# A change to a kernel

A Trainium2 kernel in raw Bass for eight cores. Each change is traced through the code before it is run; then its result is given, and at the end why.

## The inputs

From the reference program:

~~~python
kernel_name = 'mk_sandwich_d1_jaxref_1024_ee7b4f'
~~~

The reference program's inputs, by name, type and shape, before any split over the cores:

~~~text
L0_attn_x: float32 [8, 2048, 1024]
L0_attn_wq: float32 [1024, 1024]
L0_attn_wk: float32 [1024, 1024]
L0_attn_wv: float32 [1024, 1024]
L0_attn_wgq: float32 [1024, 512]
L0_attn_wgk: float32 [1024, 512]
L0_attn_wgv: float32 [1024, 512]
L0_attn_r_out_w: float32 [512, 1024]
L0_attn_gate_local_w: float32 [16, 64]
L0_attn_gate_remote_w: float32 [16, 64]
L0_attn_w_out: float32 [1024, 1024]
L0_ffn_packed_weight: int32 [262144]
L0_ffn_weight_scale: float32 [1]
L0_ffn_bias: float32 [1024]
~~~

## The kernel

This version passes the check below. Parts that the changes do not touch are left out, as marked.

~~~python
import contextlib
import numpy as np
import concourse.bass as bass
import concourse.mybir as mybir
from concourse.bass_utils import run_bass_kernel_spmd
from concourse.alu_op_type import AluOpType as OP
F32 = mybir.dt.float32
BF16 = mybir.dt.bfloat16
I32 = mybir.dt.int32
AF = mybir.ActivationFunctionType
AX = mybir.AxisListType.X
S = 2048
D = 1024
# ... lines 14 to 18 left out
NUNIT = 24
def projection(i):
    return i if i < 8 else i + 4
class Count:
    def __init__(self, sem):
        self.sem = sem
# ... lines 25 to 29 left out
def build_program():
# ... lines 31 to 41 left out
    wout_h = hbm_in("wout", [128, 8, 1024])
# ... lines 43 to 61 left out
    sb = lambda name, shape, dt=F32: es.enter_context(nc.sbuf_tensor(name, shape, dt))
    sem = lambda name: es.enter_context(nc.semaphore(name))
    def generation(*tensors):
        with contextlib.ExitStack() as g:
            return [g.enter_context(nc.sbuf_tensor(*t)) for t in tensors]
# ... lines 67 to 70 left out
    with es:
        ident = sb("identt", [128, 128])
        wg_s = sb("wgs", [128, 8, 32])
        pooled = sb("pooled", [128, 8, 64])
        gkbd = sb("gkbd", [128, 4, 128])
        gvbd = sb("gvbd", [128, 4, 128])
        stage = [sb(f"stage{i}", [128, 512]) for i in range(4)]
        gtmp = sb("gtmp", [128, 32])
        gr_tm = sb("grtm", [128, 16])
        sm = sb("small", [128, 128])
        col = lambda i, n=1: sm[:, i:i + n]
# ... lines 82 to 109 left out
        w_raw, w_sum = (wr0, wr1), (wt0, wt1)
# ... lines 111 to 130 left out
        x_ring, h_tm, vB12 = (xr0, xr1, xr2, xr3), (ht0, ht1), v_sum[3]
        lpT, lp, rst, grT = (lpT0, lpT1), (lp0, lp1), (rst0, rst1), (grT0, grT1)
        xs, mix, remg, z = (xs0, xs1), (mx0, mx1), (rm0, rm1), (z0, z1)
        (U1, U2, U3), (bias_bc, upper, lower, lmask) = region(
            "RU", 1536,
            [(f"U{i}", [128, 512], F32) for i in range(1, 4)],
            [("biasbc", [128, D], F32), ("uppers", [128, 128], I32), ("lowers", [128, 128], F32),
             ("lmasks", [128, 2, 64], F32)])
        ppS = es.enter_context(nc.psum_tensor("ppS", [128, 4, 512], F32))
        psum = [ppS[:, i] for i in range(4)]
        psum += [es.enter_context(nc.psum_tensor(f"pp{i}", [128, 512], F32))[:] for i in range(4, 8)]
# ... lines 142 to 148 left out
        ws_col, eps = col(126), col(127)
# ... lines 150 to 152 left out
        d_id, d_small, d_gw = sem("d_id"), sem("d_small"), sem("d_gw")
        d_x = [sem(f"d_x{i}") for i in range(4)]
        d_wl = [sem(f"d_wl{i}") for i in range(2)]
        d_wr = [sem(f"d_wr{i}") for i in range(2)]
# ... lines 157 to 169 left out
        d_wo = sem("d_wo")
        p_hT, p_gp, p_gkv, p_m = sem("p_hT"), sem("p_gp"), sem("p_gkv"), sem("p_m")
        p_1, p_2, p_3, p_4, p_5, p_6, p_7 = [sem(f"p_{i}") for i in range(1, 8)]
# ... lines 173 to 175 left out
        a_ln, a_rs1, a_hT, a_gp = sem("a_ln"), sem("a_rs1"), sem("a_hT"), sem("a_gp")
        a_u1, a_u2, a_u3, a_c21 = sem("a_u1"), sem("a_u2"), sem("a_u3"), sem("a_c21")
        a_gkv, a_m, a_le, a_lpT, a_grT = (sem("a_gkv"), sem("a_m"), sem("a_le"), sem("a_lpT"),
                                          sem("a_grT"))
# ... lines 180 to 187 stand in the diff
        v_ls, v_lp, v_gr, v_rm = sem("v_ls"), sem("v_lp"), sem("v_gr"), sem("v_rm")
        v_nm, v_p2, v_r, v_mix = sem("v_nm"), sem("v_p2"), sem("v_r"), sem("v_mix")
# ... lines 190 to 200 left out
        def sync_program(E):
            def load_x(t):
                if t >= 4:
                    E.wait_ge(v_h, t - 3)
                E.dma_start(out=x_ring[t % 4][:], in_=x_h[128 * t:128 * (t + 1), :]
                            ).then_inc(d_x[t % 4], 16)
# ... lines 207 to 216 stand in the diff
                                "p c (k n) -> p c k n", n=128)
                            ).then_inc((d_wr if right else d_wl)[slot], 16)
            def load_vB(n, t):
                E.dma_start(out=t[:], in_=wv_h[n]).then_inc(d_vB[n], 16)
            load_x(0)
# ... lines 222 to 257 stand in the diff
            E.dma_start(out=wgv_s[:], in_=wgv_h).then_inc(d_wg, 16)
            E.wait_ge(p_gkv, 2)
            E.dma_start(out=wgqT_s[:], in_=wgqT_h).then_inc(d_wm, 16)
            E.dma_start(out=rout_s[:], in_=rout_h).then_inc(d_wm, 16)
            E.wait_ge(p_3, NUNIT)
            E.wait_ge(v_c11, NUNIT)
            E.wait_ge(v_c22, NUNIT)
            E.wait_ge(v_c12, NUNIT)
# ... lines 266 to 269 left out
            E.dma_start(out=bias_bc[:], in_=bass.AP(bias_h.tensor, 0, [[0, 128], [1, D]])
# ... lines 271 to 276 left out
            for i in range(4):
                E.wait_ge(d_st[i], 16 * (NUNIT + 2))
            for c in range(4):
# ... lines 280 to 288 stand in the diff
                E.dma_start(out=v_ring[T % 4][:], in_=v_d[T]).then_inc(d_v[T % 4], 16)
# ... lines 290 to 296 left out
            def store_rem(bk):
                for mp in range(4):
                    n = 4 * bk + mp
                    E.wait_ge(v_rm, n + 1)
                    E.dma_start(out=rem_d[2 * bk:2 * bk + 2, :, 256 * mp:256 * (mp + 1)
                                          ].rearrange("t p n -> p t n"),
                                in_=rst[n % 2][:]).then_inc(d_rs[n % 2], 16)
            def spread_gates(bk):
# ... lines 305 to 310 left out
                for hp in range(2):
                    E.dma_start(out=grb[bk % 2][64 * hp:64 * hp + 64],
                                in_=bass.AP(gr_d.tensor, 4096 * bk + 1024 * hp,
# ... lines 314 to 316 left out
            for bk in range(8):
                if 1 <= bk < 7:
                    store_rem(bk - 1)
# ... lines 320 to 325 stand in the diff
                        load_k(T)
# ... lines 327 to 374 left out
        def tensor_program(E):
            def transpose_h(t):
                E.wait_ge(v_h, t + 1)
                if t:
                    E.wait_ge(a_hT, 2 * t)
                for half in range(2):
                    for r in range(4):
                        c = 4 * half + r
                        i = E.matmul(psum[6 + half][:, 128 * r:128 * (r + 1)],
                                     h_tm[t % 2][:, 128 * c:128 * (c + 1)], ident[:],
                                     is_transpose=True, start=True, stop=True)
                    i.then_inc(p_hT, 1)
            def factors(u, p):
                P, r = divmod(u, 12)
                block = lambda tb, kh: hfm[:, 2 * P + tb, 4 * kh:4 * kh + 4]
# ... lines 390 to 397 left out
            def wait_weights(u, p):
# ... lines 399 to 408 left out
                if p in (1, 2):
                    E.wait_ge(d_wl[i % 2], 16 * (i // 2 + 1))
                elif p == 3:
                    E.wait_ge(d_wr[i % 2], 16 * (i // 2 + 1))
                else:
                    E.wait_ge(g_t, 4 * i + {5: 1, 6: 2, 7: 3, 4: 4}[p])
            def product(u, p, bank, start, done):
                wait_weights(u, p)
                a, b = factors(u, p)
                r = u % 12
                for k in range(4):
                    if r >= 8:
                        j = r - 8
                        i = E.matmul(bank, a[:, k, 128 * j:128 * (j + 1)], b[:, k],
                                     start=start and k == 0, stop=(k == 3),
                                     skip_group_check=True)
                    else:
                        i = E.matmul(bank, b[:, k], a[:, k], start=start and k == 0,
                                     stop=(k == 3), skip_group_check=True)
                i.then_inc(done, 1)
            def piece(u, p, bank, j, done):
# ... lines 430 to 433 left out
                                 stop=(j == 3 and k == 3), skip_group_check=True)
# ... lines 435 to 475 stand in the diff
                E.wait_ge(a_hT, 2 * j + 2)
                for n in range(2):
                    if j == 0:
                        E.wait_ge(d_wl[n], 16)
                    piece(n, 1, bank_x(n), j, p_1)
                    if n == 0 and j < 3:
                        transpose_h(j + 1)
                    piece(n, 2, bank_z(n), j, p_2)
            for t in range(4, 8):
                transpose_h(t)
            def latents():
                E.wait_ge(d_wg, 32)
                E.wait_ge(v_pool, 16)
                E.wait_ge(a_hT, 32)
                for bank, w in ((6, wgk_s), (7, wgv_s)):
                    for c in range(4):
                        for k in range(8):
                            i = E.matmul(psum[bank][:, 64 * c:64 * c + 64],
# ... lines 494 to 496 left out
            def fold():
                E.wait_ge(d_wm, 32)
                E.wait_ge(a_gkv, 4)
                for ib in range(8):
                    if ib >= 2:
                        E.wait_ge(a_m, ib - 1)
                    for c in range(4):
                        i = E.matmul(psum[4 + ib % 2][:, 128 * c:128 * (c + 1)],
                                     wgqT_s[:, c, 128 * ib:128 * (ib + 1)], gkbd[:, c],
                                     start=True, stop=True)
                    i.then_inc(p_m, 1)
            def folded_values(c):
# ... lines 509 to 523 stand in the diff
            E.wait_ge(v_c11, NUNIT)
            fold()
            def latent_scores(t):
# ... lines 527 to 530 left out
                for k in range(8):
                    h = hfm[:, t // 4, k, 128 * (t % 4):128 * (t % 4) + 128]
# ... lines 533 to 542 stand in the diff
                bk = t // 2
# ... lines 544 to 546 left out
                for c, rows in enumerate(chunks(bk)):
                    i = E.matmul(psum[5][0:rows, 128 * c:128 * (c + 1)],
# ... lines 549 to 554 left out
                E.matmul(psum[3][0:16, 0:128], gr_tm[:], ident[:],
                         is_transpose=True, start=True, stop=True).then_inc(p_grT, 1)
            def remote(bk, mp):
                n = 4 * bk + mp
                if mp == 0:
                    E.wait_ge(a_lpT, 2 * bk + 2)
                if n >= 2:
                    E.wait_ge(v_rm, n - 1)
                bank = psum[6 + n % 2]
                rows = chunks(bk)
                for ml in range(2):
                    out = bank[:].rearrange("p (t m n) -> p t m n", t=2, m=2)[:, :, ml]
                    for c, r in enumerate(rows):
                        m = 2 * mp + ml
                        i = E.matmul(out, Gp[0:r, c, 128 * m:128 * (m + 1)], lpT[bk % 2][0:r, c],
                                     start=(c == 0), stop=(c == len(rows) - 1))
                i.then_inc(p_r, 1)
            E.wait_ge(a_m, 8)
# ... lines 573 to 587 stand in the diff
                t, q = divmod(d, ND)
                if d:
                    E.wait_ge(a_exp, 4 * d)
                else:
                    E.wait_ge(a_gp, 8)
# ... lines 593 to 619 left out
            def values(d):
# ... lines 621 to 628 left out
                elif d % 2 == 0:
                    E.wait_ge(v_mix, d // 2)
                for pair in range(2):
# ... lines 632 to 634 left out
                    for term in range(max(0, 1 - t), 3 if t >= 2 else 2):
                        for hi in range(2):
# ... lines 637 to 639 left out
                            i = E.matmul(psum[5][64 * hi:64 * hi + 64,
# ... lines 641 to 646 left out
            def out_proj(w, half, *ks):
                for k in ks:
                    if k == 0:
                        E.wait_ge(v_mix, 2 * w + 1)
# ... lines 651 to 657 stand in the diff
                    wo = (wo_b if k >= 4 else wo_a)[:, k % 4, 512 * half:512 * (half + 1)]
                    i = E.matmul(psum[6], mix[w % 2][:, k], wo, start=(k == 0), stop=(k == 7))
                    if k == 7:
                        i.then_inc(p_w, 1)
            def transpose_k(e, half):
# ... lines 663 to 668 left out
                for r in range(4):
                    c = 4 * half + r
                    i = E.matmul(psum[7][:, 128 * r:128 * (r + 1)], u[:, 128 * c:128 * (c + 1)],
                                 ident[:], is_transpose=True, start=True, stop=True)
                i.then_inc(p_kT, 1)
            def ffn(f, half):
# ... lines 675 to 679 left out
                for ic in range(8):
                    i = E.matmul(psum[7], kT[:, ic], tern[:, ic, 512 * half:512 * (half + 1)],
# ... lines 682 to 712 left out
        def vector_program(E):
            step = Count(v_step)
            def chained(instr):
                E.wait_ge(v_step, step.inc(instr))
# ... lines 717 to 721 left out
            E.memset(eps, 1.0e-5).then_inc(v_eps, 1)
# ... lines 723 to 725 left out
            E.memset(gvbd[:], 0.0).then_inc(v_zero, 1)
            def statistics(t):
                xr = x_ring[t % 4]
                E.wait_ge(d_x[t % 4], 16 * (t // 4 + 1))
                if t:
                    E.wait_ge(v_var1, t)
                bn(0, xr, 0)
                bn(0, xr, 1).then_inc(v_st1, 1)
            def variance(t):
# ... lines 735 to 737 left out
                aggregate(0).then_inc(v_var1, 1)
            def normalise(t):
                E.wait_ge(a_rs1, t + 1)
                chained(E.scalar_tensor_tensor(col(c_nb), col(c_mv), -1.0, col(c_rs), OP.mult,
                                               OP.mult))
                if t >= 2:
                    E.wait_ge(p_hT, 2 * (t - 1))
                E.tensor_scalar(h_tm[t % 2][:], x_ring[t % 4][:], col(c_rs), col(c_nb), OP.mult,
                                OP.add).then_inc(v_h, 1)
            def ln1(t):
                statistics(t)
                variance(t)
                normalise(t)
            def pool(t):
                E.wait_ge(a_hT, 2 * t + 2)
                j = t % 4
# ... lines 754 to 780 stand in the diff
                    E.wait_ge(a_hT, 2 * (8 * P + 4 + j) + 2)
                    if P:
                        E.wait_ge(p_7 if n == 3 else p_5, 12)
                    a21 = hfm[:, 2 * P + 1, 0:4, cols]
                    if n == 1:
                        E.tensor_tensor(h_sum[0][:, :, cols], a21, hfm[:, 2 * P + 1, 4:8, cols], OP.add
                                        ).then_inc(v_s1, 1)
                    else:
                        E.tensor_tensor(h_sum[2][:, :, cols], hfm[:, 2 * P, 0:4, cols], a21, OP.subtract
                                        ).then_inc(v_s3, 1)
            def scale(u):
                return 0.125 if u % 12 < 4 else 1.0
            def block_11(u):
                E.wait_ge(p_2, u + 1)
                E.wait_ge(a_u1, u + 1)
                if u:
                    E.wait_ge(d_st[0], 16 * u)
                E.scalar_tensor_tensor(stage[0][:], psum[3 if u == 1 else 4], scale(u), U1[:],
                                       OP.mult, OP.add).then_inc(v_c11, 1)
            def block_22(u):
                E.wait_ge(p_5, u + 1)
                E.wait_ge(a_u3, u + 1)
                if u:
                    E.wait_ge(d_st[2], 16 * u)
                E.scalar_tensor_tensor(stage[2][:], psum[2 + u % 2], scale(u), U3[:],
                                       OP.mult, OP.add).then_inc(v_c22, 1)
            def block_12(u):
                E.wait_ge(p_3, u + 1)
                E.wait_ge(a_u2, u + 1)
                if u:
                    E.wait_ge(d_st[3], 16 * u)
                E.scalar_tensor_tensor(stage[3][:], psum[2 + u % 2], scale(u), U2[:],
                                       OP.mult, OP.add).then_inc(v_c12, 1)
            statistics(0)
            for t in range(8):
                variance(t)
# ... lines 817 to 845 stand in the diff
            def unpack(n):
# ... lines 847 to 852 left out
            E.wait_ge(p_3, NUNIT)
            E.tensor_copy(MW[:, :, 0:32], wg_s[:]).then_inc(v_wgc, 1)
            E.wait_ge(d_small, 80)
            chained(E.tensor_scalar(ws_col, ws_col, 1.0 / 127.0, None, OP.mult))
            def latent_shift(t):
                bk, b = t // 2, t % 2
                o, w = off(bk), width(bk)
# ... lines 860 to 866 stand in the diff
                chained(E.reduce_max(col(c_mx, 8), every.rearrange("p (n h) -> p h n", h=8), axis=AX))
                if t >= 2:
                    E.wait_ge(p_lpT, t - 1)
                E.tensor_tensor(lp[b][:, 0:w].rearrange("p (n h) -> p n h", h=8),
                                every.rearrange("p (n h) -> p n h", h=8),
                                bass.AP(sm, c_mx, [[128, 128], [0, w // 8], [1, 8]]),
                                OP.subtract).then_inc(v_ls, 1)
            def latent_norm(t):
# ... lines 875 to 877 left out
                chained(E.tensor_scalar(gtmp[:], gtmp[:], 1.0, None, OP.add))
                E.reciprocal(gl_s[:, t], gtmp[:, 16:32])
                if t:
                    E.wait_ge(p_grT, t)
                E.reciprocal(gr_tm[:], gtmp[:, 0:16]).then_inc(v_gr, 1)
                probs = lp[b][:, 0:w]
                chained(E.reduce_sum(col(c_sum, 8), probs.rearrange("p (n h) -> p h n", h=8), axis=AX))
                chained(E.reciprocal(col(c_sum, 8), col(c_sum, 8)))
                view = probs.rearrange("p (n h) -> p n h", h=8)
                E.tensor_tensor(view, view, bass.AP(sm, c_sum, [[128, 128], [0, w // 8], [1, 8]]),
                                OP.mult).then_inc(v_lp, 1)
            def gate_remote(bk, mp):
                n = 4 * bk + mp
                E.wait_ge(p_r, n + 1)
                if mp == 0:
                    E.wait_ge(d_grb[bk % 2], 32 * (bk // 2 + 1))
                if n >= 2:
                    E.wait_ge(d_rs[n % 2], 16 * (n // 2))
                E.tensor_tensor(rst[n % 2][:],
                                psum[6 + n % 2].rearrange("p (t n) -> p t n", t=2),
                                grb[bk % 2][:, :, 256 * mp:256 * (mp + 1)], OP.mult
                                ).then_inc(v_rm, 1)
            for t in range(NT):
                latent_shift(t)
                latent_norm(t)
                if t < 4:
# ... lines 904 to 910 stand in the diff
                t = d // ND
                heads = ppS[:, 2 * pair:2 * pair + 2]
                every = bass.AP(upper, 0, [[128, 128], [0, 2], [1, 128]])
                oldest = heads[:, :, 0:128] if t >= 2 else bass.AP(sm, 88, [[128, 128], [0, 2],
                                                                            [0, 128]])
                E.wait_ge(p_sc, 4 * d + 2 * pair + 2)
                chained(E.copy_predicated(heads[:, :, 256:384], every, oldest))
                E.reduce_max(col(c_nm + 4 * (d % 2) + 2 * pair, 2),
                             heads[:, :, 128 if t else 256:384], axis=AX, negate=True
                             ).then_inc(v_nm, 1)
            def factor(d):
# ... lines 922 to 926 left out
                chained(E.reciprocal(col(c, 4), col(c_l + 4 * (d % 2), 4)))
                E.tensor_tensor(col(c, 4), col(c, 4), gl_s[:, t, 4 * q:4 * q + 4], OP.mult
                                ).then_inc(v_r, 1)
            def newest(d, pair):
                E.wait_ge(a_pt, 2 * d + pair + 1)
                E.wait_ge(p_pv, d)
                E.tensor_tensor(P2[pair][:], PT[pair][:, :, 1],
                                bass.AP(lower, 0, [[128, 128], [0, 2], [1, 128]]), OP.mult
# ... lines 935 to 945 left out
            def residual(e):
# ... lines 947 to 952 left out
                E.scalar_tensor_tensor(y1[e % 3][:], ao[e % 2][:], col(c_rs + 1), xs[e % 2][:],
                                       OP.mult, OP.add).then_inc(v_y1, 1)
# ... lines 955 to 959 left out
            def quantize(e):
# ... lines 961 to 966 left out
                E.tensor_scalar(u[:], u[:], col(c_s), MAGIC, OP.mult, OP.add).then_inc(v_k, 1)
                E.tensor_scalar(col(c_fsc + e % 2), col(c_d), ws_col, None, OP.mult)
            def ffn_out(f, half):
# ... lines 970 to 973 left out
                E.scalar_tensor_tensor(z[f % 2][:, hs], psum[7], col(c_fsc + f % 2),
                                       bias_bc[:, hs], OP.mult, OP.add).then_inc(v_z, 1)
            for d in range(ND * (NT + 4)):
# ... lines 977 to 1025 left out
                if t == 0:
                    gate_remote(6 + q // 2, 2 * (q % 2))
                    gate_remote(6 + q // 2, 2 * (q % 2) + 1)
        def scalar_program(E):
            lns = Count(a_ln)
            def rsqrt(c, done):
                E.wait_ge(a_ln, lns.inc(E.activation(col(c_rs + c), col(c_mv + 2 * c + 1), AF.Ln,
                                                     bias=eps)))
                E.activation(col(c_rs + c), col(c_rs + c), AF.Exp, scale=-0.5).then_inc(done, 1)
            def rs1(t):
                E.wait_ge(v_var1, t + 1)
                if t:
                    E.wait_ge(v_h, t)
                rsqrt(0, a_rs1)
            def hT_out(t):
                for half in range(2):
                    E.wait_ge(p_hT, 2 * t + half + 1)
                    E.copy(hfm[:, t // 4, 4 * half:4 * half + 4, 128 * (t % 4):128 * (t % 4) + 128],
                           psum[6 + half][:].rearrange("p (k n) -> p k n", n=128)
                           ).then_inc(a_hT, 1)
            def scale(u):
                return 0.125 if u % 12 < 4 else 1.0
            def partial(u, out, done, taken, freed):
# ... lines 1049 to 1060 stand in the diff
                E.wait_ge(done, u + 1)
                if r >= 8:
                    out = v_d[8 * P + 4 * rows + r - 8, :, 512 * half:512 * (half + 1)]
                    src = stage[n][:]
                else:
                    tb = 2 * P + rows
                    out = (k_d if r >= 4 else q_d)[4 * tb:4 * tb + 4, :, 4 * half + r % 4
                                                   ].rearrange("t p n -> p t n")
                    src = stage[n][:].rearrange("p (t n) -> p t n", n=128)
                E.dma_start(out=out, in_=src).then_inc(d_st[n], 16)
            E.wait_ge(v_eps, 1)
# ... lines 1072 to 1106 stand in the diff
                    E.wait_ge(p_gkv, j + 1)
                    for hp in range(2):
                        rows = slice(64 * hp, 64 * hp + 64)
                        E.activation(dst[rows, :, 64 * hp:64 * hp + 64],
                                     psum[6 + j][rows, 0:256].rearrange("p (c n) -> p c n", n=64),
                                     AF.Copy, scale=1.0 / 32.0).then_inc(a_gkv, 1)
            def fold_out():
                for ib in range(8):
                    E.wait_ge(p_m, ib + 1)
                    E.copy(MW[:, ib, 32:544].rearrange("p (n h) -> p h n", h=8),
                           psum[4 + ib % 2][:].rearrange("p (h n) -> p h n", n=64)
                           ).then_inc(a_m, 1)
            def folded_values_out(c):
                for half in range(2):
# ... lines 1121 to 1132 stand in the diff
            store(NUNIT - 1, 3, v_c12)
            fold_out()
            def latent_exp(t):
                w = width(t // 2)
                E.wait_ge(v_ls, t + 1)
                E.activation(gtmp[:], gtmp[:], AF.Exp, scale=-1.0).then_inc(a_le, 1)
                E.activation(lp[t % 2][:, 0:w], lp[t % 2][:, 0:w], AF.Exp, scale=0.125
                             ).then_inc(a_le, 1)
            def latents_T_out(t):
# ... lines 1142 to 1148 left out
                if full:
                    i = E.copy(dst[:, 0:full, 128 * b:128 * b + 128],
                               psum[5][:, 0:128 * full].rearrange("p (c n) -> p c n", n=128))
                if full < len(rows):
                    i = E.copy(dst[0:64, full, 128 * b:128 * b + 128],
                               psum[5][0:64, 128 * full:128 * full + 128])
                i.then_inc(a_lpT, 1)
                E.wait_ge(p_grT, t + 1)
                if bk >= 2:
                    E.wait_ge(d_gr[bk % 2], 16 * (bk // 2))
# ... lines 1159 to 1166 stand in the diff
            def exps(d, pair):
                n = 256 if d >= ND else 128
                for hi in range(2):
# ... lines 1170 to 1173 left out
                    E.activation(Pb[d % 2][:, j, 256 - n:256], ppS[:, j, 384 - n:384],
                                 AF.Exp, bias=col(c_nm + 4 * (d % 2) + j),
                                 accum_out=col(c_l + 4 * (d % 2) + j)).then_inc(a_exp, 1)
            def p_out(d, pair):
# ... lines 1178 to 1180 left out
                src = psum[4].rearrange("p (h s n) -> p h s n", s=2, n=128)
                if d >= ND:
                    E.copy(PT[pair][:], src).then_inc(a_pt, 1)
                else:
                    E.copy(PT[pair][:, :, 1], src[:, :, 1]).then_inc(a_pt, 1)
            def attn_out(w, half):
# ... lines 1187 to 1189 left out
                E.copy(ao[w % 2][:, 512 * half:512 * (half + 1)], psum[6]).then_inc(a_ao, 1)
# ... lines 1191 to 1197 left out
            for d in range(ND * (NT + 4)):
# ... lines 1199 to 1221 left out
                if q == 1 and third:
# ... lines 1223 to 1225 left out
                    E.activation(yo[g % 2][:], z[g % 2][:], AF.Identity, scale=col(c_rs + 3),
                                 bias=col(c_nb + 3)).then_inc(a_n4, 1)
# ... lines 1228 to 1234 left out
        def gpsimd_program(E):
            def weight_sums(i):
                slot = i % 2
                b11, b21, b12, b22 = [w_raw[slot][:, c] for c in range(4)]
                t1, t2, t3, t4 = [w_sum[slot][:, c] for c in range(4)]
                E.wait_ge(d_wl[slot], 16 * (i // 2 + 1))
                E.wait_ge(d_wr[slot], 16 * (i // 2 + 1))
                if i >= 2:
                    E.wait_ge(p_3, projection(i - 2) + 1)
# ... lines 1244 to 1248 left out
                E.tensor_tensor(t4, b21, t2, OP.subtract).then_inc(g_t, 1)
            def value_weight_sums():
# ... lines 1251 to 1256 stand in the diff
                E.wait_ge(g_tv, 1)
                E.tensor_tensor(t2, vB22[:], t1, OP.subtract).then_inc(g_tv, 1)
                E.tensor_tensor(t3, vB22[:], vB12[:], OP.subtract).then_inc(g_tv, 1)
                E.wait_ge(g_tv, 3)
                E.tensor_tensor(t4, vB21[:], t2, OP.subtract).then_inc(g_tv, 1)
            def sums(P):
                for j in range(4):
                    cols = slice(128 * j, 128 * (j + 1))
                    E.wait_ge(v_s1, 4 * P + j + 1)
                    if P:
                        E.wait_ge(p_6, 12)
                    E.tensor_tensor(h_sum[1][:, :, cols], h_sum[0][:, :, cols], hfm[:, 2 * P, 0:4, cols],
                                    OP.subtract).then_inc(g_s2, 1)
                for j in range(4):
                    cols = slice(128 * j, 128 * (j + 1))
                    E.wait_ge(g_s2, 4 * P + j + 1)
                    if P:
                        E.wait_ge(p_3, 12)
                    E.tensor_tensor(h_sum[3][:, :, cols], hfm[:, 2 * P, 4:8, cols], h_sum[1][:, :, cols],
                                    OP.subtract).then_inc(g_s4, 1)
            def unpack(n):
# ... lines 1278 to 1280 left out
                if n == 0:
                    E.wait_ge(p_3, NUNIT)
# ... lines 1283 to 1291 stand in the diff
            weight_sums(8)
            weight_sums(9)
            sums(1)
# ... lines 1295 to 1298 left out
            for d in range(ND * (NT + 4)):
                t, q = divmod(d, ND)
                n = 256 if t else 128
                if d < NSLOT:
                    E.wait_ge(v_r, d + 1)
                    for j in range(4):
                        i = E.tensor_scalar(Pb[d % 2][:, j, 256 - n:256], Pb[d % 2][:, j, 256 - n:256],
                                            col(c_r + 4 * (d % 2) + j), None, OP.mult)
# ... lines 1307 to 1382 left out
~~~

## The check

Each version is built for the chip and then run in the instruction-level simulator with its race detector on. The run must end, and the outputs must be finite and agree with the reference within bounds. A version can fail by a data race, a semaphore race, a deadlock, NaN or inf, wrong values, a read of memory that it has not written, or a refusal by the build. The simulator fills memory that was never written with NaN and refuses most reads of bytes that still belong to an earlier tile.

## Change 1, to the kernel above

~~~diff
--- before.py
+++ after.py
@@ -180,8 +180,8 @@
         a_exp, a_pt, a_ao, a_rs2 = sem("a_exp"), sem("a_pt"), sem("a_ao"), sem("a_rs2")
         a_rs3, a_kT, a_rs4, a_n4 = sem("a_rs3"), sem("a_kT"), sem("a_rs4"), sem("a_n4")
         v_st1 = sem("v_st1")
-        v_step, v_var1, v_h, v_pool, v_wg = (sem("v_step"), sem("v_var1"), sem("v_h"),
-                                             sem("v_pool"), sem("v_wg"))
+        v_step, v_var1, v_h, v_pool = sem("v_step"), sem("v_var1"), sem("v_h"), sem("v_pool")
+        v_gl, v_gr2 = sem("v_gl"), sem("v_gr2")
         v_eps, v_zero, v_wgc = sem("v_eps"), sem("v_zero"), sem("v_wgc")
         v_c11, v_c22, v_c12, v_s1, v_s3 = (sem("v_c11"), sem("v_c22"), sem("v_c12"), sem("v_s1"),
                                            sem("v_s3"))
@@ -207,10 +207,10 @@
             def load_w(i, right):
                 m, slot = i % 4, i % 2
                 if i >= 2:
-                    E.wait_ge(p_3, projection(i - 2) + 1)
+                    E.wait_ge(p_3 if right else p_2, projection(i - 2) + 1)
                     E.wait_ge(g_t, 4 * (i - 2) + 4)
                     if i < 6:
-                        E.wait_ge(v_wg, i - 1)
+                        E.wait_ge(v_gr2 if right else v_gl, i - 1)
                 E.dma_start(out=w_raw[slot][:, 2 * right:2 * right + 2],
                             in_=(wk_h if i // 4 % 2 else wq_h)[m][:, 2 * right:2 * right + 2
                                                                    ].rearrange(
@@ -222,36 +222,42 @@
             E.dma_start(out=ident[:], in_=ident_h).then_inc(d_id, 16)
             load_w(0, 0)
             load_x(1)
+            load_x(2)
             load_w(1, 0)
-            load_x(2)
             load_x(3)
+            load_x(4)
+            load_x(5)
             load_w(0, 1)
-            for t in range(4, 8):
-                load_x(t)
-            load_w(1, 1)
+            load_x(6)
+            load_x(7)
             E.dma_start(out=gwl_s[:], in_=bass.AP(gwl_h.tensor, 0, [[0, 128], [1, D]])
                         ).then_inc(d_gw, 16)
             E.dma_start(out=gwr_s[:], in_=bass.AP(gwr_h.tensor, 0, [[0, 128], [1, D]])
                         ).then_inc(d_gw, 16)
+            load_w(1, 1)
             E.dma_start(out=ws_col, in_=bass.AP(ws_h.tensor, 0, [[0, 128], [1, 1]])
                         ).then_inc(d_small, 16)
             for t in range(8, 12):
                 load_x(t)
+            load_w(2, 0)
             load_vB(1, vB21)
             load_vB(3, vB22)
-            for i in range(2, 8):
+            load_w(3, 0)
+            load_w(2, 1)
+            load_w(4, 0)
+            load_x(12)
+            load_w(3, 1)
+            load_x(13)
+            load_w(5, 0)
+            load_x(14)
+            load_w(4, 1)
+            load_x(15)
+            load_vB(0, vB11)
+            load_vB(2, vB12)
+            for i in range(6, 16):
                 load_w(i, 0)
-                load_w(i, 1)
-                if i < 4:
-                    load_x(8 + 2 * i)
-                    load_x(9 + 2 * i)
-                if i == 5:
-                    E.wait_ge(v_wg, 4)
-                    load_vB(0, vB11)
-                    load_vB(2, vB12)
-            for i in range(8, 16):
-                load_w(i, 0)
-                load_w(i, 1)
+                load_w(i - 1, 1)
+            load_w(15, 1)
             E.wait_ge(p_3, projection(15) + 1)
             E.wait_ge(g_t, 64)
             E.dma_start(out=wgk_s[:], in_=wgk_h).then_inc(d_wg, 16)
@@ -280,9 +286,11 @@
                 E.dma_start(out=Gp[:, c], in_=bass.AP(g_d.tensor, 16 * 1024 * c,
                                                       [[1024, 16], [65536, 8], [1, 1024]])
                             ).then_inc(d_gp, 16)
-            E.wait_ge(p_m, 8)
-            E.dma_start(out=wo_a[:], in_=wout_h[:, 0:4]).then_inc(d_wo, 16)
-            E.dma_start(out=wo_b[:], in_=wout_h[:, 4:8]).then_inc(d_wo, 16)
+            def load_wout(k):
+                if k == 0:
+                    E.wait_ge(p_m, 8)
+                E.dma_start(out=(wo_b if k >= 4 else wo_a)[:, k % 4], in_=wout_h[:, k]
+                            ).then_inc(d_wo, 16)
             def load_k(T):
                 E.dma_start(out=k_ring[T % 4][:], in_=k_d[T]).then_inc(d_k[T % 4], 16)
             def load_v(T):
@@ -320,6 +328,9 @@
                 spread_gates(bk)
                 if bk in (1, 3, 5):
                     load_pk((bk + 1) // 2)
+                if 2 <= bk < 6:
+                    load_wout(2 * bk - 4)
+                    load_wout(2 * bk - 3)
                 if bk == 1:
                     E.wait_ge(p_lsc, 4)
                     for T in range(3):
@@ -435,41 +446,54 @@
                 if j == 3:
                     i.then_inc(done, 1)
             def bank_x(u):
-                return psum[u % 2]
+                return psum[(0, 1, 5)[u % 3]]
             def bank_y(u):
                 return psum[2 + u % 2]
             def bank_z(u):
                 return psum[3 if u == 1 else 4]
+            def product_1(u):
+                if u >= 3:
+                    E.wait_ge(a_c21, u - 2)
+                product(u, 1, bank_x(u), True, p_1)
+            def product_2(u):
+                E.wait_ge(v_c11, u)
+                product(u, 2, bank_z(u), True, p_2)
+            def product_3(u):
+                E.wait_ge(v_c22, u + 1)
+                product(u, 3, bank_y(u), False, p_3)
             def product_4(u):
                 E.wait_ge(a_u3, u + 1)
                 product(u, 4, bank_x(u), False, p_4)
-            def product_3(u):
-                E.wait_ge(v_c22, u + 1)
-                product(u, 3, bank_y(u), False, p_3)
-            def unit(u):
-                if u >= 2:
-                    E.wait_ge(a_c21, u - 1)
-                    product(u, 1, bank_x(u), True, p_1)
-                if u:
-                    product_4(u - 1)
+            def product_5(u):
                 if u >= 2:
                     E.wait_ge(v_c12, u - 1)
                 elif u == 1:
                     E.wait_ge(v_c11, 2)
                 product(u, 5, bank_y(u), True, p_5)
-                if u:
-                    product_3(u - 1)
+            def product_6(u):
                 E.wait_ge(a_u1, u + 1)
                 product(u, 6, bank_x(u), False, p_6)
+            def product_7(u):
+                E.wait_ge(a_u2, u + 1)
+                product(u, 7, bank_x(u), False, p_7)
+            def step(u):
+                if u != 1:
+                    product_5(u)
+                if u:
+                    product_4(u - 1)
+                    product_3(u - 1)
+                if 3 <= u < 7:
+                    transpose_h(2 * u + 3)
+                product_6(u)
+                if u == 0:
+                    product_5(1)
+                elif u < NUNIT - 1:
+                    product_2(u + 1)
+                product_7(u)
+                if u < NUNIT - 2:
+                    product_1(u + 2)
                 if 2 <= u < 6:
                     transpose_h(2 * u + 4)
-                if u >= 2:
-                    E.wait_ge(v_c11, u)
-                    product(u, 2, bank_z(u), True, p_2)
-                E.wait_ge(a_u2, u + 1)
-                product(u, 7, bank_x(u), False, p_7)
-                if 2 <= u < 6:
-                    transpose_h(2 * u + 5)
             E.wait_ge(d_id, 16)
             transpose_h(0)
             for j in range(4):
@@ -509,15 +533,14 @@
                 for half in range(2):
                     n = 2 * c + half
                     if n == 0:
-                        E.wait_ge(a_c21, NUNIT)
-                        E.wait_ge(v_c12, NUNIT)
-                    if n >= 3:
-                        E.wait_ge(a_gp, n - 2)
-                    E.matmul(psum[n % 3], gvbd[:, c], rout_s[:, c, 512 * half:512 * (half + 1)],
+                        E.wait_ge(a_gkv, 4)
+                    if n >= 2:
+                        E.wait_ge(a_gp, n - 1)
+                    E.matmul(psum[6 + n % 2], gvbd[:, c], rout_s[:, c, 512 * half:512 * (half + 1)],
                              start=True, stop=True).then_inc(p_gp, 1)
             for n in range(NUNIT):
-                unit(n)
-                if n == 22:
+                step(n)
+                if n == 21:
                     latents()
             product_4(NUNIT - 1)
             product_3(NUNIT - 1)
@@ -533,10 +556,10 @@
                     i = E.matmul(psum[4][:, 0:n], h, MW[:, k, 32 - off(bk):32 - off(bk) + n],
                                  start=(k == 0), stop=(k == 7))
                 if bk == 7:
-                    E.wait_ge(a_gp, 8)
+                    E.wait_ge(v_c12, NUNIT)
                     for k in range(8):
                         h = hfm[:, t // 4, k, 128 * (t % 4):128 * (t % 4) + 128]
-                        i = E.matmul(psum[t - 14][:, 0:32], h, MW[:, k, 0:32],
+                        i = E.matmul(psum[t - 12][:, 0:32], h, MW[:, k, 0:32],
                                      start=(k == 0), stop=(k == 7))
                 i.then_inc(p_lsc, 1)
             def transpose_latents(t):
@@ -573,15 +596,21 @@
             E.wait_ge(v_wgc, 1)
             for t in range(NT):
                 latent_scores(t)
-                if t < 4:
-                    folded_values(t)
-                if t == 4:
+                if t < 2:
+                    folded_values(2 * t)
+                    folded_values(2 * t + 1)
+                if t == 5:
                     E.wait_ge(d_gp, 64)
-                if t >= 4:
+                    remote(0, 0)
+                    remote(0, 1)
+                if t >= 6:
                     remote((t - 4) // 2, 2 * (t % 2))
                 if t:
                     transpose_latents(t - 1)
-                if t >= 4:
+                if t == 5:
+                    remote(0, 2)
+                    remote(0, 3)
+                if t >= 6:
                     remote((t - 4) // 2, 2 * (t % 2) + 1)
             transpose_latents(NT - 1)
             def scores(d):
@@ -651,7 +680,7 @@
                         if w or half:
                             E.wait_ge(a_ao, 2 * w + half)
                         else:
-                            E.wait_ge(d_wo, 32)
+                            E.wait_ge(d_wo, 128)
                             E.wait_ge(v_rm, 32)
                     if k == 4:
                         E.wait_ge(v_mix, 2 * w + 2)
@@ -754,27 +783,26 @@
                 E.reduce_sum(pooled[:, :, 4 * t:4 * t + 4],
                              hfm[:, t // 4, :, 128 * j:128 * (j + 1)].rearrange(
                                  "p k (s q) -> p k s q", q=32), axis=AX).then_inc(v_pool, 1)
-            def gate_weights(m):
-                E.wait_ge(d_wl[m % 2], 16 * (m // 2 + 1))
-                E.wait_ge(d_wr[m % 2], 16 * (m // 2 + 1))
-                E.wait_ge(*((v_wg, m) if m else (d_gw, 32)))
-                for right in range(2):
-                    block = w_raw[m % 2][:, 2 * right:2 * right + 2].rearrange(
-                        "p a k n -> p (a k) n")
-                    p = 4 * right + m
-                    for side, gw in ((0, gwr_s), (1, gwl_s)):
-                        gview = bass.AP(gw, 128 * p, [[D, 128], [0, 8], [1, 128]])
-                        chained(E.tensor_tensor(prod[:], block, gview, OP.mult))
-                        heads = prod[:].rearrange("p k (h d) -> p k h d", d=64)
-                        if side == 0:
-                            i = E.reduce_sum(bass.AP(wg_s, p, [[256, 128], [32, 8], [8, 2]]), heads,
-                                             axis=AX)
-                        else:
-                            i = E.reduce_sum(wg_s[:, :, 16 + 2 * p:18 + 2 * p], heads, axis=AX)
-                        if side and right:
-                            i.then_inc(v_wg, 1)
-                        else:
-                            chained(i)
+            def gate_weights(m, right):
+                E.wait_ge((d_wr if right else d_wl)[m % 2], 16 * (m // 2 + 1))
+                if m == 0 and right == 0:
+                    E.wait_ge(d_gw, 32)
+                elif right:
+                    E.wait_ge(v_gl, m + 1)
+                else:
+                    E.wait_ge(v_gr2, m)
+                block = w_raw[m % 2][:, 2 * right:2 * right + 2].rearrange("p a k n -> p (a k) n")
+                p = 4 * right + m
+                for side, gw in ((0, gwr_s), (1, gwl_s)):
+                    gview = bass.AP(gw, 128 * p, [[D, 128], [0, 8], [1, 128]])
+                    chained(E.tensor_tensor(prod[:], block, gview, OP.mult))
+                    heads = prod[:].rearrange("p k (h d) -> p k h d", d=64)
+                    if side == 0:
+                        chained(E.reduce_sum(bass.AP(wg_s, p, [[256, 128], [32, 8], [8, 2]]), heads,
+                                             axis=AX))
+                    else:
+                        E.reduce_sum(wg_s[:, :, 16 + 2 * p:18 + 2 * p], heads, axis=AX
+                                     ).then_inc(v_gr2 if right else v_gl, 1)
             def sums(P, n):
                 for j in range(4):
                     cols = slice(128 * j, 128 * (j + 1))
@@ -817,29 +845,43 @@
                 if t < 7:
                     statistics(t + 1)
                 normalise(t)
-                if t in (4, 5):
-                    block_11(t - 4)
             sums(0, 1)
+            block_11(0)
             sums(0, 3)
+            block_11(1)
             for n in range(NUNIT):
                 if n < 2:
-                    for t in range(4 * n, 4 * n + 4):
-                        pool(t)
+                    pool(4 * n)
+                    pool(4 * n + 1)
                 if 2 <= n < 6:
-                    for t in (2 * n + 4, 2 * n + 5):
-                        ln1(t)
+                    ln1(2 * n + 4)
                 if n < 4:
-                    gate_weights(n)
-                if 3 <= n < 7:
-                    pool(2 * n + 2)
-                    pool(2 * n + 3)
+                    gate_weights(n, 0)
+                elif n == 4:
+                    pool(8)
+                    pool(9)
+                elif n == 5:
+                    pool(11)
                 if n:
                     block_12(n - 1)
                 if n == 11:
                     sums(1, 1)
-                if n >= 2:
-                    block_11(n)
+                if n < 4:
+                    gate_weights(n, 1)
+                elif n < 6:
+                    ln1(2 * n + 5)
+                    pool(2 * n + 2)
+                if 0 < n < NUNIT - 1:
+                    block_11(n + 1)
                 block_22(n)
+                if n < 2:
+                    pool(4 * n + 2)
+                    pool(4 * n + 3)
+                elif n < 4:
+                    ln1(2 * n + 5)
+                elif n == 6:
+                    for t in range(13, 16):
+                        pool(t)
                 if n == 11:
                     sums(1, 3)
             block_12(NUNIT - 1)
@@ -860,7 +902,7 @@
                 E.wait_ge(p_lsc, t + 1)
                 if t:
                     E.wait_ge(a_le, 2 * t)
-                E.tensor_copy(gtmp[:], psum[4 if bk < 7 else t - 14][:, 0:32])
+                E.tensor_copy(gtmp[:], psum[4 if bk < 7 else t - 12][:, 0:32])
                 seen = psum[4][:, o + w - 64:o + w]
                 chained(E.tensor_tensor(seen, seen, lmask[:, b], OP.add))
                 every = psum[4][:, o:o + w]
@@ -904,7 +946,10 @@
                     unpack(t)
                 elif t >= 6:
                     unpack(t - 2)
-                if t >= 4:
+                if t == 5:
+                    for mp in range(4):
+                        gate_remote(0, mp)
+                if t >= 6:
                     gate_remote((t - 4) // 2, 2 * (t % 2))
                     gate_remote((t - 4) // 2, 2 * (t % 2) + 1)
             def shift(d, pair):
@@ -1049,12 +1094,14 @@
                 E.wait_ge(done, u + 1)
                 if u:
                     E.wait_ge(freed, u)
-                E.activation(out[:], psum[u % 2], AF.Copy, scale=scale(u)).then_inc(taken, 1)
+                E.activation(out[:], psum[(0, 1, 5)[u % 3]], AF.Copy, scale=scale(u)
+                             ).then_inc(taken, 1)
             def block_21(u):
                 E.wait_ge(p_4, u + 1)
                 if u:
                     E.wait_ge(d_st[1], 16 * u)
-                E.activation(stage[1][:], psum[u % 2], AF.Copy, scale=scale(u)).then_inc(a_c21, 1)
+                E.activation(stage[1][:], psum[(0, 1, 5)[u % 3]], AF.Copy, scale=scale(u)
+                             ).then_inc(a_c21, 1)
             def store(u, n, done):
                 P, r = divmod(u, 12)
                 rows, half = int(n in (1, 2)), int(n in (2, 3))
@@ -1072,35 +1119,37 @@
             E.activation(col(90), eps, AF.Ln)
             rs1(0)
             for t in range(8):
-                if t < 4:
+                if t < 7:
                     rs1(t + 1)
                 hT_out(t)
-                if t in (3, 4):
-                    partial(t - 3, U1, p_1, a_u1, v_c11)
-                if t in (4, 5):
-                    store(t - 4, 0, v_c11)
-                if 3 <= t < 6:
-                    rs1(t + 2)
+                if t == 3:
+                    partial(0, U1, p_1, a_u1, v_c11)
+            store(0, 0, v_c11)
+            partial(1, U1, p_1, a_u1, v_c11)
+            store(1, 0, v_c11)
             for n in range(NUNIT):
                 if 2 <= n < 6:
                     rs1(2 * n + 4)
-                if n >= 2:
-                    partial(n, U1, p_1, a_u1, v_c11)
-                if 2 <= n < 6:
-                    rs1(2 * n + 5)
                 if n:
                     block_21(n - 1)
                     store(n - 1, 1, a_c21)
                     store(n - 1, 2, v_c22)
+                if 3 <= n < 7:
+                    hT_out(2 * n + 3)
+                if n:
                     store(n - 1, 3, v_c12)
                 partial(n, U2, p_6, a_u2, v_c12)
+                if 4 <= n < 6:
+                    rs1(2 * n + 5)
+                if 0 < n < NUNIT - 1:
+                    store(n + 1, 0, v_c11)
+                partial(n, U3, p_7, a_u3, v_c22)
+                if n < NUNIT - 2:
+                    partial(n + 2, U1, p_1, a_u1, v_c11)
+                if 2 <= n < 4:
+                    rs1(2 * n + 5)
                 if 2 <= n < 6:
                     hT_out(2 * n + 4)
-                if n >= 2:
-                    store(n, 0, v_c11)
-                partial(n, U3, p_7, a_u3, v_c22)
-                if 2 <= n < 6:
-                    hT_out(2 * n + 5)
             def latents_out():
                 E.wait_ge(v_zero, 1)
                 for j, dst in ((0, gkbd), (1, gvbd)):
@@ -1121,12 +1170,11 @@
                     n = 2 * c + half
                     E.wait_ge(p_gp, n + 1)
                     E.wait_ge(d_st[n % 4], 16 * (NUNIT + n // 4))
-                    E.copy(stage[n % 4][:], psum[n % 3]).then_inc(a_gp, 1)
+                    E.copy(stage[n % 4][:], psum[6 + n % 2]).then_inc(a_gp, 1)
                     E.wait_ge(a_gp, n + 1)
                     E.dma_start(out=g_d[2 * c:2 * c + 2, :, 512 * half:512 * (half + 1)
                                         ].rearrange("h n o -> (h n) o"), in_=stage[n % 4][:]
                                 ).then_inc(d_st[n % 4], 16)
-            latents_out()
             block_21(NUNIT - 1)
             store(NUNIT - 1, 1, a_c21)
             store(NUNIT - 1, 2, v_c22)
@@ -1159,8 +1207,9 @@
                 E.copy(grT[bk % 2][:, b], psum[3][0:16, 0:128]).then_inc(a_grT, 1)
             for t in range(NT):
                 latent_exp(t)
-                if t < 4:
-                    folded_values_out(t)
+                if t < 2:
+                    folded_values_out(2 * t)
+                    folded_values_out(2 * t + 1)
                 if t:
                     latents_T_out(t - 1)
             latents_T_out(NT - 1)
@@ -1251,6 +1300,7 @@
                 t1, t2, t3, t4 = [t[:] for t in v_sum]
                 E.wait_ge(v_h, NT)
                 E.wait_ge(p_hT, 2 * NT)
+                E.wait_ge(v_gr2, 4)
                 for n in range(4):
                     E.wait_ge(d_vB[n], 16)
                 E.tensor_tensor(t1, vB12[:], vB11[:], OP.subtract).then_inc(g_tv, 1)
@@ -1283,9 +1333,10 @@
                 E.tensor_copy(out, pk_t[:]).then_inc(g_pk, 1)
                 E.wait_ge(g_pk, n + 1)
                 E.tensor_scalar(out, out, 1.0, None, OP.subtract).then_inc(g_tern, 1)
+            E.wait_ge(v_h, 7)
             weight_sums(0)
+            sums(0)
             weight_sums(1)
-            sums(0)
             for i in range(2, 8):
                 weight_sums(i)
             value_weight_sums()
~~~

### Trace

**Step 1. The hunks, in order.**
- Semaphores: `v_wg` goes; `v_gl` and `v_gr2` come in.
- `load_w`: the left half waits on `p_2`, the right on `p_3`; gate waits use the new names.
- SP: load order altered, right halves trailing left ones; the `v_wg` wait before `vB11`/`vB12` goes.
- `load_wout(k)` replaces two `wo` DMAs; eight DMAs, `d_wo` to 128.
- PE: `bank_x` becomes banks 0, 1, 5; `unit` becomes `step`; `folded_values` uses banks 6/7 and waits `a_gkv`; latents follow step 21.
- Last-block scores: banks 2/3 instead of 0/1, with a `v_c12` wait. `remote` and `gate_remote` for block 0 move to t=5.
- DVE: `gate_weights(m, right)`, order of `pool`, `ln1`, `block_11` altered.
- ACT: banks in `partial` and `block_21`; loop order altered; the line `latents_out()` is deleted; `folded_values_out` uses 6/7, two per t.
- Pool: `v_gr2` wait before value sums; `sums(0)` before `weight_sums(1)`.

**Step 2. Weight slots.** Can `load_w(2, 0)` overwrite slot 0 early? It waits `p_2` 1, `g_t` 4 and `v_gl` 1. The left half is read by products 1 and 2, by `weight_sums(0)` and by `gate_weights(0, 0)`. Product 1 of unit 0 precedes product 2 on PE, and the Trainium skill says matmuls complete in program order, so `p_2` covers both. The right half waits `p_3` 1, `g_t` 4, `v_gr2` 1, which names its readers. For i=6 and later the gate wait falls away, and gates run only for m=0..3, which i=2..5 have covered.

**Step 3. First trips of the pipeline.** `step(0)`: product 5 of unit 0 needs `g_t` 1; product 6 needs `a_u1` 1; product 5 of unit 1 needs `v_c11` 2. ACT gives `partial(0)`, `store(0,0)`, `partial(1)` before its loop, and DVE gives `block_11(0)` and `block_11(1)` before its loop, so `v_c11` reaches 2. Then product 7, and product 1 of unit 2 into bank 5, needing `d_wl[0]` 32. That load needs `v_gl` 1, from `gate_weights(0, 0)` in DVE trip 0, ahead of `block_22(0)`. No cycle here.

**Step 4. Middle trips.** SP places `load_x(12)` (waits `v_h` 9) ahead of `load_w(3, 1)`. `v_h` 9 comes from `ln1(8)` in DVE trip 2, after `block_22(1)`, which needs only step 1. `load_x(13)` needs `v_h` 10, from `ln1(9)` at the end of DVE trip 2, after `block_22(2)`; step 2 needs `g_t` for i=2, loaded already. Step 3 transposes tile 9 before product 6, and ACT trip 3 calls `hT_out(9)` before `partial(3, U2)`; the orders agree. `load_x(15)` needs `v_h` 12, from trip 3. Step 5 transposes tile 13: `ln1(13)` is in DVE trip 4 before `block_11(5)`, with `rs1(13)` in ACT trip 4 after `partial(4, U2)`, which needs product 6 of step 4. These run.

**Step 5. Pool counts.** Trips 0 and 1 give tiles 0-7, trip 4 gives 8, 9, 10, trip 5 gives 11, 12, trip 6 gives 13-15: sixteen, so `v_pool` reaches 16 for `latents()`.

**Step 6. `vB11` and `vB12` without the `v_wg` wait.** Do they land on `prod` or another gate buffer? The aliasing lines are left out. `load_x(15)` just before waits `v_h` 12, which DVE issues in trip 3 after `gate_weights(3, 1)`; ScalarE/VectorE queues are strict FIFO per the Trainium skill, and `ln1(11)` holds waits on `v_step` after it. Nothing printed shows an overlap.

**Step 7. Bank rotation.** Unit u uses (0, 1, 5)[u % 3]. `product_1(u)` waits `a_c21` u-2, so `block_21(u-3)`, the last reader of the same bank, is finished. Unit 3 waits 1. This closes for all u up to 23.

**Step 8. The tail.** After step 23 PE runs `product_4(23)`, `product_3(23)`, `E.wait_ge(v_c11, NUNIT)` and `fold()`. Its first waits are `E.wait_ge(d_wm, 32)` and `E.wait_ge(a_gkv, 4)`. Who increments `a_gkv`? The printed increment is inside `latents_out`, four times: two `j` by two `hp`. The old ACT program called it once, just before `block_21(NUNIT - 1)`. The diff has `-            latents_out()` there and adds no call elsewhere.

Could a call stand in the unseen text? `latents_out` is defined after the unit loop, so no call can be inside that loop. The printed ACT text then runs through `folded_values_out`, `block_21(23)`, the stores, `store(NUNIT - 1, 3, v_c12)`, `fold_out()`, and the `latent_exp` definitions and loop. An unseen later call would come after `fold_out()`, whose first instruction waits `p_m` 1, and `p_m` comes only from `fold()`. Even such a call would be too late.

So `a_gkv` stays 0. PE stops in `fold` before `p_m` moves, ACT stops in `fold_out` at `p_m` 1, and SP's `load_wout(0)` wait on `p_m` 8 cannot be met either. `p_gkv` itself still rises, so the loads after it are not at fault.

**Step 9. Would a race come first?** The removed `a_c21` wait in `folded_values`, and `fold` writing bank 5 at ib=1 while `block_21(23)` reads bank 5, look unordered if `a_gkv` had come early. In this version PE never gets past the `a_gkv` wait, so those matmuls never issue. The same holds for banks 6/7 in `folded_values`, the scores in banks 2/3 and the early `remote` calls: all lie behind `fold`.

**Step 10. New operands.** `load_wout` slices `wo_a[:, k % 4]` from `wout_h[:, k]`, 1024 wide on both sides; eight DMAs by 16 give 128, as waited. The gate operands keep their old shapes. No refusal appears.

**Step 11. Weighing.** The hang is certain on every schedule, because the sole writer of `a_gkv` and of the latents into `gkbd`/`gvbd` is no longer called. The earlier units trace without a cycle or a visible race. The forecast is a run that goes through all 24 units and then stops with PE at `a_gkv` and ACT at `p_m`.

Verdict before the run: it deadlocks (chance of passing: 2 in 100).

### Result

The version deadlocked.

~~~text
DeadlockException: Deadlock detected!
simulate(): machine quiescent with 5 timeline(s) still parked — deadlock:
  Core 0: PE is stuck at I-1423 (EventSemaphore, just before kernel.py:528): a_gkv (Sem175) is 0 and must be >= 4. Nothing found on this core adds to it.
  Core 0: DVE is stuck at I-5946 (EventSemaphore, just before kernel.py:905): p_lsc (Sem157) is 0 and must be >= 1. PE I-1471 (Matmult, kernel.py:556) would add 1, but comes 48 instructions after I-1423, where PE is stuck; 15 more instructions would add to it.
  Core 0: SP is stuck at I-11620 (EventSemaphore, just after kernel.py:281): d_st0 (Sem119) is 384 and must be >= 416. ACT I-9059 (DMACopy, kernel.py:1175) would add 16, but comes 23 instructions after I-9036, where ACT is stuck; 1 more instruction would add to it.
  Core 0: ACT is stuck at I-9036 (EventSemaphore, just before kernel.py:1165): p_m (Sem149) is 0 and must be >= 1. PE I-1427 (Matmult, kernel.py:528) would add 1, but comes 4 instructions after I-1423, where PE is stuck; 7 more instructions would add to it.
  Core 0: PL is stuck at I-11013 (EventSemaphore, just before kernel.py:1333): v_pk (Sem227) is 0 and must be >= 1. DVE I-5964 (TensorScalarPtr, kernel.py:893) would add 1, but comes 18 instructions after I-5946, where DVE is stuck; 15 more instructions would add to it.
~~~

## Trying a fix

Step 8 found it: PE waits at kernel.py:528 for `a_gkv` 4 and has 0, since `latents_out()` is uncalled; ACT's `p_m` wait follows. The call must follow `block_21(23)`, or `fold` races on bank 5. Separately, bank 3 scores collide with gate transposes.

~~~diff
--- before.py
+++ after.py
@@ -557,8 +557,8 @@
                                  start=(k == 0), stop=(k == 7))
                 if bk == 7:
-                    E.wait_ge(v_c12, NUNIT)
+                    E.wait_ge(a_c21, NUNIT)
                     for k in range(8):
                         h = hfm[:, t // 4, k, 128 * (t % 4):128 * (t % 4) + 128]
-                        i = E.matmul(psum[t - 12][:, 0:32], h, MW[:, k, 0:32],
+                        i = E.matmul(psum[t - 14][:, 0:32], h, MW[:, k, 0:32],
                                      start=(k == 0), stop=(k == 7))
                 i.then_inc(p_lsc, 1)
@@ -903,5 +903,5 @@
                 if t:
                     E.wait_ge(a_le, 2 * t)
-                E.tensor_copy(gtmp[:], psum[4 if bk < 7 else t - 12][:, 0:32])
+                E.tensor_copy(gtmp[:], psum[4 if bk < 7 else t - 14][:, 0:32])
                 seen = psum[4][:, o + w - 64:o + w]
                 chained(E.tensor_tensor(seen, seen, lmask[:, b], OP.add))
@@ -1180,4 +1180,5 @@
             store(NUNIT - 1, 2, v_c22)
             store(NUNIT - 1, 3, v_c12)
+            latents_out()
             fold_out()
             def latent_exp(t):
~~~

After the last stores ACT has waited for `a_c21`, `v_c22` and `v_c12` at 24, so `a_gkv` 4 releases banks 0 to 3 and 5, and `fold` can run. Gate scores in banks 0 and 1 stay clear of the transpose of tile 14 into bank 3, which could overwrite tile 15 before DVE copies it. The reordered tail has never run, and left-out aliases or waits may hide another fault. Chance of passing: 77 in 100.

The patched version passed the check.

The run confirms that the patched version completes, with `a_gkv` supplied; it was not run on a chip. The patch cures the hang. "Must follow `block_21(23)`" is too strong: the old place with `E.wait_ge(a_c21, NUNIT)` in `fold` would also order bank 5. The late call also puts `fold` behind `block_12(23)`, which reads bank 3, a bank that `fold` does not write. "Collide" guesses at left-out waits in `transpose_latents`; the bank hunks give up the move to banks 2/3 and were not tested alone.

## Why change 1 failed

The rule is in the code: a wait for at least a count needs increments that are actually issued. The ACT call just before `block_21(NUNIT - 1)` issued them before the change.

That old place was also safe for `fold`: unit 23 then used bank 1 for `block_21`, and `fold` writes banks 4 and 5. With the new rotation it is bank 5, so the restored call needs an order against that read as well.

A chip would hang too: the Trainium skill's page on debugging hangs names unsatisfiable semaphore waits as a usual cause.

The trace in hindsight. Step 8 decided it.

Step 9 is false in part: "The removed `a_c21` wait in `folded_values`" does not leave those matmuls unordered, because they now write banks 6 and 7, which `block_21` never reads; `E.wait_ge(a_gkv, 4)` covers the latents read from them.

Its other half, `fold` writing bank 5 beside `block_21(23)`, is sound (23 % 3 = 2, bank 5) for a call at the old place. The patched version avoids it: ACT waits for `a_c21` at 24 in `store(NUNIT - 1, 1, a_c21)` before it calls `latents_out()`.

Step 9 named the scores in banks 2/3 only as lying behind `fold`, and missed a hazard in bank 3. `latent_scores(15)` writes `psum[3][:, 0:32]`, and then `transpose_latents(14)` writes `psum[3][0:16, 0:128]`. No printed wait puts DVE's copy for tile 15 between them. Left-out lines could hold one, and no run reached this with banks 2 and 3.

Step 6 on aliasing and step 10 on the shape of `wo_a` rested on left-out lines; the patched version, which keeps both, passed.

To carry over. When a change moves a stage on one engine, as `latents()` on PE here, check that the paired function on the other engine is still called, by finding for each remaining wait a call that issues its increments. A function that is still defined increments nothing. When putting a call back, check it against the banks as the change now assigns them.
